# A change to a kernel

A Trainium2 kernel in raw Bass. Each change is traced through the code before it is run; then its result is given, and at the end why.

## The inputs

From the reference program:

~~~python
kernel_name = 'mk_decoder_preln_d2_seqx_r8_105e98'
~~~

The reference program's inputs, by name, type and shape:

~~~text
x: float32 [16, 128, 256]
ctx_1024: float32 [16, 128, 128]
mask_BxS2_bf1: bool [16, 128]
L0_attn_Wqkv: float32 [768, 256]
L0_attn_Wout: float32 [256, 256]
L0_xattn_Wq: float32 [256, 2048]
L0_xattn_Wk: float32 [128, 2048]
L0_xattn_Wv: float32 [128, 2048]
L0_xattn_Wo: float32 [2048, 256]
L0_xattn_gq: float32 [128]
L0_xattn_gk: float32 [128]
L0_ffn_router_weight: float32 [8, 256]
L0_ffn_sh_gate: float32 [1024, 256]
L0_ffn_sh_up: float32 [1024, 256]
L0_ffn_sh_down: float32 [256, 1024]
L0_ffn_r_gate: float32 [128, 256]
L0_ffn_r_up: float32 [128, 256]
L0_ffn_r_down: float32 [256, 128]
L1_attn_Wq: float32 [256, 256]
L1_attn_bq: float32 [256]
L1_attn_Wk: float32 [256, 64]
L1_attn_bk: float32 [64]
L1_attn_Wv: float32 [256, 64]
L1_attn_bv: float32 [64]
L1_attn_Wo: float32 [256, 256]
L1_attn_bo: float32 [256]
L1_xattn_Wq: float32 [256, 2048]
L1_xattn_Wk: float32 [128, 1024]
L1_xattn_Wv: float32 [128, 1024]
L1_xattn_Wo: float32 [2048, 256]
L1_ffn_gate_w: float32 [1024, 256]
L1_ffn_up_w: float32 [1024, 256]
L1_ffn_down_w: float32 [256, 1024]
~~~

## The kernel

This version passes the check below. Parts that the changes do not touch are left out, as marked.

~~~python
import numpy as np
import concourse.bass as bass
from concourse import mybir
from contextlib import ExitStack
F32 = mybir.dt.float32
BF16 = mybir.dt.bfloat16
F32R = mybir.dt.float32r
I32 = mybir.dt.int32
HIGH_BITS = -(1 << 12)
ALU = mybir.AluOpType
ACT = mybir.ActivationFunctionType
AX = mybir.AxisListType
P = 128
BATCHES = 16
PARTS = ((0, 0), (0, 1), (1, 0))
EMBED = 256
EC = EMBED // P
LN_EPS = 1e-5
NEG = -1e30
def nonneg(count):
    return max(count, 0) if isinstance(count, int) else count
class Chain:
    def __init__(self, engine, sem, per):
        self.engine, self.sem, self.per = engine, sem, per
# ... lines 25 to 42 left out
class Core:
    def __init__(self, nc, ctx):
# ... lines 45 to 62 left out
        self.banks = [ctx.enter_context(nc.psum_tensor(f"bank{n}", [P, 512], F32)) for n in range(8)]
# ... lines 64 to 74 left out
        self.core, self.nc, self.name, self.ctx = core, core.nc, name, ctx
        self.h = self.sbuf("h", [P, EMBED], F32)
        self.hT = self.sbuf("hT", [P, EC, P], F32)
# ... lines 78 to 86 left out
    def sbuf(self, name, shape, dtype=F32):
        return self.ctx.enter_context(self.nc.sbuf_tensor(f"{self.name}_{name}", shape, dtype))
# ... lines 89 to 92 left out
        last = [s.num for s in self.core.semaphores[1 - self.parity]]
# ... lines 94 to 129 left out
        self.core, self.batches = layer.core, batches
# ... lines 131 to 135 left out
        core, columns = self.core, slice(first, first + self.batches)
# ... lines 137 to 148 left out
        core, columns = self.core, slice(first, first + self.batches)
# ... lines 150 to 191 left out
def load_weights(sp, core, n, dram, places=None, parts=2):
# ... lines 193 to 203 left out
def batch_there(b):
    return not isinstance(b, int) or 0 <= b < BATCHES
def causal_attention(nc, core, dram, weights, next_weights, high_weights, low_weights):
# ... lines 207 to 214 left out
    with ExitStack() as ctx:
        layer = Layer(core, n, "causal", ctx)
        sem, sbuf = layer.sem, layer.sbuf
# ... lines 218 to 234 left out
        hT = [layer.hT, place(EC * P, "p (c t) -> p c t", c=EC)]
# ... lines 236 to 250 left out
        bank_h, bank_qk, bank_qkT = core.banks[5:8]
# ... lines 252 to 285 left out
        def _(pool):
# ... lines 287 to 305 left out
            def split_weights(b, s):
# ... lines 307 to 311 left out
                pool.tensor_tensor(slice_of(high_weights, b), part, slice_of(low_weights, b).bitcast(F32),
                                   ALU.subtract).then_inc(weights_split, 1)
# ... lines 314 to 625 left out
def pool_round(pool, scratch, out, step, done):
    step(pool.tensor_tensor(scratch.scaled[:, :], scratch.scaled[:, :], scratch.rounder[:, :], ALU.add))
    step(pool.tensor_tensor(scratch.scaled[:, :], scratch.scaled[:, :], scratch.rounder[:, :], ALU.subtract))
# ... lines 629 to 636 left out
def there(i):
    return not isinstance(i, int) or 0 <= i < TOTAL_GROUPS
# ... lines 639 to 650 left out
def normed_cross_attention(nc, core, dram, next_weights, high_weights, low_weights):
# ... lines 652 to 656 left out
    with ExitStack() as ctx:
        layer = Layer(core, n, "cross1", ctx)
        sem, sbuf = layer.sem, layer.sbuf
# ... lines 660 to 666 left out
        probsT = [sbuf(f"{half}_probsT", [P, PER, P], F32R) for half in ("high", "low")]
        heads = [[sbuf(f"{half}_heads{x}", [P, PER, P], F32R) for half in ("high", "low")] for x in range(2)]
        wo_split = [sbuf(f"{half}_wo", [P, HEADS, EMBED], F32R) for half in ("high", "low")]
        context = [sbuf(f"context{s}", [P, P]) for s in range(2)]
        context_halves = [[sbuf(f"{half}_context{s}", [P, P], F32R) for half in ("high", "low")] for s in range(2)]
        high = [sbuf(f"high{s}", [P, EC + 1, P], F32R) for s in range(2)]
        low = [sbuf(f"low{s}", [P, EC + 1, P], F32R) for s in range(2)]
# ... lines 674 to 702 left out
        def fused_weights(k, half):
            return wo_split[half][:, 2 * k:2 * k + 2, :].rearrange("p h n -> p (h n)")
        def loads(b, s):
            return 16 * ((b - s) // 2 + 1) if isinstance(b, int) else (b - s) * 8 + 16
# ... lines 707 to 721 left out
        def _(pool):
# ... lines 723 to 745 left out
            def low_context(b, s):
                pool.wait_ge(context_high, b + 1)
                pool.tensor_tensor(context_halves[s][1][:, :], context[s][:, :],
                                   context_halves[s][0][:, :].bitcast(F32), ALU.subtract).then_inc(context_low, 1)
            def step(t, s):
                for g in range(GROUPS):
# ... lines 752 to 762 left out
                    if isinstance(i, int) and i == -1:
# ... lines 764 to 766 left out
        def _(act):
# ... lines 768 to 770 left out
            def copy_high(b, s):
                act.wait_ge(layer.hT_filled, b + 1)
                act.wait_ge(q_filled, nonneg(GROUPS * (b - 1)))
                act.wait_ge(k_filled, nonneg(GROUPS * (b - 1)))
                act.activation(high[s][:, :, :], bank_kT[:, 0:EMBED + P].rearrange("p (c t) -> p c t", t=P),
                               ACT.Copy).then_inc(high_ready, 1)
# ... lines 777 to 813 left out
            for k in range(FUSED):
                copy_fused(k)
                if k == TURNED_AFTER:
                    copy_high(0, 0)
            act.wait_ge(small_ready, 1)
            def step(t, s):
                for g in range(GROUPS):
                    i = GROUPS * t + g
                    if g == 1 and batch_there(t + 1) and i > 0:
                        copy_high(t + 1, 1 - s)
# ... lines 824 to 840 left out
        def _(dve):
            def fused_lows(k):
                dve.wait_ge(fused_high, k + 1)
                dve.tensor_tensor(fused_weights(k, 1), fused_banks[k][:, :], fused_weights(k, 0).bitcast(F32),
                                  ALU.subtract).then_inc(fused_low, 1)
# ... lines 846 to 867 left out
            def make_low_heads(i, x):
                dve.wait_ge(heads_high, i + 1)
                dve.tensor_tensor(heads[x][1][:, :, :], four(bank_out), heads[x][0][:, :, :].bitcast(F32),
                                  ALU.subtract).then_inc(heads_low, 1)
            def make_low_probsT(i):
                dve.wait_ge(probsT_high, i + 1)
                dve.tensor_tensor(probsT[1][:, :, :], four(bank_probsT), probsT[0][:, :, :].bitcast(F32), ALU.subtract)\
# ... lines 875 to 883 left out
            def make_low(b, s):
                dve.wait_ge(high_ready, b + 1)
                dve.tensor_tensor(low[s][:, :, :], bank_kT[:, 0:EMBED + P].rearrange("p (c t) -> p c t", t=P),
                                  high[s][:, :, :].bitcast(F32), ALU.subtract).then_inc(halves_ready, 1)
            layer.dve_normalise(dve, 0)
            for k in range(FUSED):
                fused_lows(k)
                if k == TURNED_AFTER:
                    make_low(0, 0)
# ... lines 893 to 900 left out
            def step(t, s):
                for g in range(GROUPS):
# ... lines 903 to 909 left out
                    if g == 1 and batch_there(t + 1) and i > 0:
                        make_low(t + 1, 1 - s)
# ... lines 912 to 929 left out
                    if isinstance(i, int) and i == -1:
# ... lines 931 to 933 left out
        def _(pe):
            pe.wait_ge(core.weights_loaded[n], 16 * WEIGHT_PARTS)
            def turn(bank, sources, filled):
                for j, source in enumerate(sources):
                    last = pe.transpose(bank[:, j * P:(j + 1) * P], source, core.ident[:, :])
                last.then_inc(filled, 1)
            def turn_h(b, s):
                pe.wait_ge(layer.h_ready, b + 1)
                pe.wait_ge(context_loaded[s], loads(b, s))
                pe.wait_ge(kT_ready, nonneg(GROUPS * (b - 1) + 2))
                turn(bank_kT, [layer.h[:, 0:P], layer.h[:, P:2 * P], context[s][:, :]], layer.hT_filled)
            for k in range(FUSED):
# ... lines 946 to 952 left out
                if k == TURNED_AFTER:
                    turn_h(0, 0)
            def add_halves(out, s, chunks, first_column, g):
                jobs = [(c, a, b) for c in chunks for a, b in PARTS]
                for k, (c, a, b) in enumerate(jobs):
                    at = first_column + c % EC * HEADS * D + g * PER * D
                    half = (high, low)[a][s]
                    last = pe.matmul(out, half[:, c, :], split_weights[b][:, at:at + PER * D],
# ... lines 961 to 1019 left out
            def step(t, s):
                for g in range(GROUPS):
# ... lines 1022 to 1029 left out
                    if turned_h is not None:
                        turn_h(t + 1, 1 - s)
# ... lines 1032 to 1047 left out
def pair_there(p):
    return not isinstance(p, int) or 0 <= p < PAIRS
# ... lines 1050 to 1052 left out
INTER = 1024
GATE_UP_JOBS, TURNED_EARLY = 2 * EC * INTER // 512, 4
def gate_up_job(k):
    return k % (2 * EC) // EC, k % EC, k // (2 * EC)
def job_source(weights, k, i):
    w, c, half = gate_up_job(k)
    at = w * EC * INTER + (4 * half + i) * EMBED + c * P
    return weights[:, at:at + P]
def job_target(split, k):
    w, c, half = gate_up_job(k)
    at = w * EC * INTER + c * INTER + half * 512
    return split[:, at:at + 512]
def masked_cross_attention(nc, core, dram, next_weights, quantised_h, split):
# ... lines 1066 to 1068 left out
    BOTH = 2
# ... lines 1070 to 1076 left out
    with ExitStack() as ctx:
        layer = Layer(core, n, "cross4", ctx)
        sem, sbuf = layer.sem, layer.sbuf
# ... lines 1080 to 1091 left out
        wo_split = [sbuf(f"{half}_wo", [P, HEADS, EMBED], F32R) for half in ("high", "low")]
        areas = [region[:, k * JOBS * P:(k + 1) * JOBS * P] for k in range(6)]
        qT, probs, probsT = ([four(a) for a in areas[2 * k:2 * k + 2]] for k in range(3))
        heads = [[sbuf(f"{half}_heads{x}", [P, JOBS, P], F32R) for half in ("high", "low")] for x in range(2)]
        hT = [[sbuf(f"{half}_hT{s}", [P, EC, BOTH, P], F32R) for half in ("high", "low")] for s in range(2)]
# ... lines 1097 to 1109 left out
        scratch = [Scratch(layer, f"weights{k}", SLICE) for k in range(2)]
# ... lines 1111 to 1122 left out
        bank_q, bank_h, bank_scores = core.banks[0], core.banks[1], core.banks[2:4]
# ... lines 1124 to 1130 left out
        high_ready, low_ready = sem("high_ready"), sem("low_ready")
# ... lines 1132 to 1142 left out
        FUSED_BANKS = (0, 2, 3, 4, 5, 6, 7, 0, 2, 3, 4, 5, 6, 7, 4, 5)
        TURNED_AFTER = (2, 5)
        FIRST_LAID = 2
        def fused_weights(k, half):
            if k < FUSED_QK:
                c, g = k // HEADS_PER_BANK, k % HEADS_PER_BANK
                return wqk_split[half][:, c, g * 512:(g + 1) * 512]
            h = (k - FUSED_QK) * 2
            return wo_split[half][:, h:h + 2, :].rearrange("p h n -> p (h n)")
        def pair_ahead(p):
            return pair_there(p) and (not isinstance(p, int) or BOTH * p < QUANTISED_AHEAD)
        def loads(p, s):
            return 16 * ((p - s) // 2 + 1) if isinstance(p, int) else (p - s) * 8 + 16
# ... lines 1156 to 1175 left out
        def _(pool):
# ... lines 1177 to 1186 left out
            def round_h(q, part):
# ... lines 1188 to 1192 left out
                elif part == 1:
                    pool.wait_ge(h_round_chain, base + 1)
                    pool.tensor_tensor(scaled[:, :], scaled[:, :], rounder[:, :], ALU.subtract)\
# ... lines 1196 to 1223 left out
        def _(act):
# ... lines 1225 to 1230 left out
            def copy_hT(b, p, s, k):
# ... lines 1232 to 1234 left out
                act.activation(contextT[s][:, k, :], bank_h[:, EMBED:EMBED + P], ACT.Copy)
                act.activation(hT[s][0][:, :, k, :], bank_h[:, 0:EMBED].rearrange("p (c t) -> p c t", c=EC),
# ... lines 1237 to 1313 left out
        def _(dve):
# ... lines 1315 to 1317 left out
            dve.tensor_scalar(key_bias[:, :], core.mask[:, :], 1.0, -NEG, ALU.subtract, ALU.mult)\
# ... lines 1319 to 1359 left out
            def make_low_hT(b, s, k):
                dve.wait_ge(high_ready, b + 1)
                dve.tensor_tensor(hT[s][1][:, :, k, :], bank_h[:, 0:EMBED].rearrange("p (c t) -> p c t", c=EC),
                                  hT[s][0][:, :, k, :].bitcast(F32), ALU.subtract).then_inc(low_ready, 1)
            for k in range(FUSED):
                dve.wait_ge(fused_high, k + 1)
                dve.tensor_tensor(fused_weights(k, 1), core.banks[FUSED_BANKS[k]][:, :],
                                  fused_weights(k, 0).bitcast(F32), ALU.subtract).then_inc(fused_low, 1)
                if k in TURNED_AFTER:
                    make_low_hT(TURNED_AFTER.index(k), 0, TURNED_AFTER.index(k))
            def make_low_heads(i, x):
                dve.wait_ge(heads_high, i + 1)
                dve.tensor_tensor(heads[x][1][:, :, :], four(bank_out), heads[x][0][:, :, :].bitcast(F32),
                                  ALU.subtract).then_inc(heads_low, 1)
# ... lines 1374 to 1385 left out
            def scale_slice(b, k):
                if isinstance(b, int) and b == 0:
# ... lines 1388 to 1399 left out
            def make_low_late_weights():
                for k in range(TURNED_EARLY):
                    dve.wait_ge(turned_high, k + 1)
                    dve.tensor_tensor(job_target(split[1], k), core.banks[k][:, :], job_target(split[0], k).bitcast(F32),
                                      ALU.subtract).then_inc(turned_low, 1)
# ... lines 1405 to 1447 left out
        def _(pe):
            pe.wait_ge(core.weights_loaded[n], 16 * WEIGHT_PARTS)
            def fuse(k):
                if FUSED_BANKS[k] in FUSED_BANKS[:k]:
                    pe.wait_ge(fused_low, max(j for j in range(k) if FUSED_BANKS[j] == FUSED_BANKS[k]) + 1)
                bank = core.banks[FUSED_BANKS[k]]
                if k < FUSED_QK:
                    c, g = k // HEADS_PER_BANK, k % HEADS_PER_BANK
                    for j in range(HEADS_PER_BANK):
                        h = g * HEADS_PER_BANK + j
                        last = pe.matmul(bank[:, j * P:(j + 1) * P], wqT[:, h, c * P:(c + 1) * P], wkT[:, h // SHARE, :],
                                         start=True, stop=True)
                else:
                    for j in range(2):
                        h = (k - FUSED_QK) * 2 + j
                        last = pe.matmul(bank[:, j * EMBED:(j + 1) * EMBED], wvT[:, h // SHARE, :], wo[:, h, :],
                                         start=True, stop=True)
                last.then_inc(fused_filled, 1)
            def turn(bank, sources, filled):
                for j, source in enumerate(sources):
                    last = pe.transpose(bank[:, j * P:(j + 1) * P], source, core.ident[:, :])
                last.then_inc(filled, 1)
            def turn_h(b, p, s, k):
                pe.wait_ge(layer.h_ready, b + 1)
                if k == 0:
                    pe.wait_ge(keys_loaded[s], loads(p, s))
                pe.wait_ge(low_ready, nonneg(b))
                turn(bank_h, [layer.h[:, 0:P], layer.h[:, P:2 * P], keys[s][:, k, :]], layer.hT_filled)
            for k in range(FUSED):
                fuse(k)
                if k in TURNED_AFTER:
                    turn_h(TURNED_AFTER.index(k), 0, 0, TURNED_AFTER.index(k))
            def project_q(i, p, s, g):
                if i == 0:
                    pe.wait_ge(fused_low, 8)
                if g == 0:
                    pe.wait_ge(low_ready, BOTH * (p + 1))
                pe.wait_ge(qT_ready, nonneg(i))
                jobs = [(c, a, b) for c in range(EC) for a, b in PARTS]
                for j in range(PER):
                    h = g * PER + j
                    for m, (c, a, b) in enumerate(jobs):
                        last = pe.matmul(bank_q[:, j * BOTH * P:(j + 1) * BOTH * P],
                                         wqk_split[b][:, c, h * D:(h + 1) * D],
                                         hT[s][a][:, c, :, :].rearrange("p b t -> p (b t)"),
# ... lines 1493 to 1534 left out
            def turn_late_weights(jobs):
                pe.wait_ge(slice_rounded, -(-2 * EC * INTER // SLICE))
                pe.wait_ge(low_ready, BATCHES)
# ... lines 1538 to 1543 left out
            def step(t, s):
                for g in range(GROUPS):
# ... lines 1546 to 1551 left out
                    if g in (2, 5) and pair_there(t + 1) and i > 0:
                        k = (g - 2) // 3
                        turn_h(BOTH * (t + 1) + k, t + 1, 1 - s, k)
# ... lines 1555 to 1567 left out
def gated_mlp(nc, core, dram, next_weights):
    n = 2
    INTER, EXPERTS = 1024, 8
    TILES = INTER // P + 1
    QUAD = 4
# ... lines 1573 to 1578 left out
    with ExitStack() as ctx:
        layer = Layer(core, n, "mlp", ctx)
        sem, sbuf = layer.sem, layer.sbuf
        region = core.region[n % 2]
        split_weights = [sbuf(f"{name}_weights", [P, ROUTER_AT], F32R) for name in ("high", "low")]
# ... lines 1584 to 1587 left out
        hT = [sbuf(f"{name}_hT", [P, EC, QUAD * P], F32R) for name in ("high", "low")]
# ... lines 1589 to 1591 left out
        halves = [[sbuf(f"{name}_inner{s}", [P, QUAD * P], F32R) for name in ("high", "low")] for s in range(2)]
# ... lines 1593 to 1595 left out
        gap, ratio, both, share, weight_half = (sbuf(f"router{k}", [P, QUAD]) for k in range(5))
        bank_h, bank_y = core.banks[0:2], core.banks[6:8]
        bank_gate, bank_up = [core.banks[2], core.banks[4]], [core.banks[3], core.banks[5]]
        weights_high, weights_low = sem("weights_high"), sem("weights_low")
        high_ready, low_ready = sem("high_ready"), sem("low_ready")
# ... lines 1601 to 1609 left out
        def of_tile(weights, k):
            return weights[:, k * PER_TILE:(k + 1) * PER_TILE]
# ... lines 1612 to 1625 left out
        def _(pool):
            def low_inner(i):
                pool.wait_ge(inner_high, i + 1)
                pool.wait_ge(tile_down, downs(i - 2))
                pool.tensor_tensor(halves[i % 2][1][:, :], inner[i % 2][:, :],
                                   halves[i % 2][0][:, :].bitcast(F32), ALU.subtract).then_inc(inner_low, 1)
# ... lines 1632 to 1645 left out
        def _(act):
# ... lines 1647 to 1652 left out
            def high_h(q):
                for c in range(EC):
                    act.wait_ge(layer.hT_filled, EC * q + c + 1)
                    act.wait_ge(tile_filled, TILES * q)
                    act.activation(hT[0][:, c, :], bank_h[c][:, :], ACT.Copy).then_inc(high_ready, 1)
# ... lines 1658 to 1670 left out
            def copy_strips(q):
                act.wait_ge(strips_filled, q + 1)
                act.wait_ge(logits_filled, q)
                act.activation(strip_logits[:, :], bank_h[0][0:STRIP, :], ACT.Copy).then_inc(strips_copied, 1)
# ... lines 1675 to 1691 left out
        def _(dve):
            share_step = Chain(dve, share_chain, 3)
            tail_step = Chain(dve, layer.tail_chain, STATISTICS_STEPS)
            def low_weights(k):
                dve.wait_ge(weights_high, k + 1)
                dve.tensor_tensor(of_tile(split_weights[1], k), of_tile(region, k),
                                  of_tile(split_weights[0], k).bitcast(F32), ALU.subtract).then_inc(weights_low, 1)
            def normalise(q, j):
# ... lines 1700 to 1703 left out
                dve.tensor_scalar(h[:, j, :], core.batch_x(b), core.column(core.mean, b), core.column(core.rstd, b),
                                  ALU.subtract, ALU.mult).then_inc(layer.h_ready, 1)
            def low_h(q):
                for c in range(EC):
                    dve.wait_ge(high_ready, EC * q + c + 1)
                    dve.tensor_tensor(hT[1][:, c, :], bank_h[c][:, :], hT[0][:, c, :].bitcast(F32), ALU.subtract)\
                       .then_inc(low_ready, 1)
# ... lines 1711 to 1720 left out
            def best_two(q):
                dve.wait_ge(logits_filled, q + 1)
                dve.wait_ge(gap_ready, q)
                for j in range(QUAD):
                    last = dve.max(top[:, j, :], bank_h[1][:, j * EXPERTS:(j + 1) * EXPERTS])
# ... lines 1726 to 1728 left out
                dve.tensor_tensor(gap[:, :].unsqueeze(2), top[:, :, 1:2], top[:, :, 0:1], ALU.subtract)\
# ... lines 1730 to 1738 left out
            def add_routed(q):
                dve.wait_ge(tile_down, downs(TILES * q))
                dve.wait_ge(layer.x_updated, QUAD * q)
                for j in range(QUAD):
                    dve.scalar_tensor_tensor(x_routed[:, j, :], y_of(bank_h, j), weight_half[:, j:j + 1],
# ... lines 1744 to 1769 left out
            dve.tensor_tensor(router_side(1), router, router_side(0).bitcast(F32), ALU.subtract)
# ... lines 1771 to 1798 left out
        def _(pe):
            def turn_h(q):
                pe.wait_ge(routed_added, QUAD * q)
                for c in range(EC):
                    for j in range(QUAD):
                        pe.wait_ge(layer.h_ready, QUAD * q + j + 1)
                        last = pe.transpose(bank_h[c][:, j * P:(j + 1) * P], h[:, j, c * P:(c + 1) * P],
                                            core.ident[:, :])
                    last.then_inc(layer.hT_filled, 1)
            def route_strips(q):
                pe.wait_ge(low_ready, EC * (q + 1))
# ... lines 1810 to 1812 left out
                jobs = [(half, c) for half in range(2) for c in range(EC)]
                for m, (half, c) in enumerate(jobs):
                    last = pe.matmul(bank_h[0][0:STRIP, :], router_sides[:, c, :], hT[half][:, c, :],
                                     start=(m == 0), stop=(m == len(jobs) - 1))
                last.then_inc(strips_filled, 1)
            def add_strips(q):
# ... lines 1819 to 1821 left out
                for j in range(QUAD):
                    last = pe.matmul(bank_h[1][:, j * EXPERTS:(j + 1) * EXPERTS], strip_logits[:, j * P:(j + 1) * P],
                                     strips_to_experts[:, :], start=True, stop=True)
                last.then_inc(logits_filled, 1)
            def gate_and_up(i, k):
# ... lines 1827 to 1830 left out
                for which, bank in enumerate((bank_gate[i % 2], bank_up[i % 2])):
                    for m, (c, a, b) in enumerate(jobs):
                        at = k * PER_TILE + (which * EC + c) * P
                        last = pe.matmul(bank[:, :], split_weights[b][:, at:at + P], hT[a][:, c, :],
                                         start=(m == 0), stop=(m == len(jobs) - 1))
                last.then_inc(tile_filled, 1)
            def down(q, k):
# ... lines 1838 to 1844 left out
                for j in range(QUAD):
                    for m, (a, b) in enumerate(PARTS):
# ... lines 1847 to 1850 left out
                        last = pe.matmul(y_of(bank_h if k == 0 else bank_y, j),
# ... lines 1852 to 1855 left out
            turn_h(0)
            for q in range(QUADS):
# ... lines 1858 to 1866 left out
                if q + 1 < QUADS:
                    turn_h(q + 1)
# ... lines 1869 to 1871 left out
def grouped_attention(nc, core, dram, next_weights):
# ... lines 1873 to 1881 left out
    with ExitStack() as ctx:
        layer = Layer(core, n, "grouped", ctx)
        sem, sbuf = layer.sem, layer.sbuf
# ... lines 1885 to 1941 left out
        def _(pool):
# ... lines 1943 to 1968 left out
            def step(t, s):
# ... lines 1970 to 1978 left out
                if isinstance(t, int) and t == -1:
# ... lines 1980 to 1982 left out
        def _(act):
# ... lines 1984 to 2025 left out
            def copy_hT(b):
                act.wait_ge(layer.hT_filled, b + 1)
                act.wait_ge(v_filled, nonneg(b))
                act.activation(layer.hT[:, :, :], bank_misc[:, 0:EMBED].rearrange("p (c t) -> p c t", c=EC),
# ... lines 2030 to 2045 left out
            def step(t, s):
# ... lines 2047 to 2049 left out
                if batch_there(t + 2) and not (isinstance(t, int) and t == -2):
# ... lines 2051 to 2066 left out
                if isinstance(t, int) and t == -2:
# ... lines 2068 to 2076 left out
                if isinstance(t, int) and t == 1:
# ... lines 2078 to 2080 left out
        def _(dve):
            heads_step = Chain(dve, heads_chain, 1)
            tail_step = Chain(dve, layer.tail_chain, STATISTICS_STEPS)
            def row_maxima(b, s, c, pair):
                dve.wait_ge(scores_filled, GROUPS * b + SLOTS * c + 2 * pair + 2)
                if isinstance(b, int) and b == 0 and c == 0 and pair == 0:
# ... lines 2087 to 2126 left out
            def step(t, s):
# ... lines 2128 to 2143 left out
                if isinstance(t, int) and t == -1:
                    left.dve(dve, LEFT_BY_QUAD)
                if isinstance(t, int) and t == 1:
# ... lines 2147 to 2150 left out
        def _(pe):
# ... lines 2152 to 2192 left out
            def weigh_values(b, s, c):
                pe.wait_ge(probs_ready, GROUPS * b + SLOTS * (c + 1))
                if c == 0:
                    if isinstance(b, int) and b == 0:
# ... lines 2197 to 2203 left out
            def project(wt, first_column):
                for m in range(EC):
                    for c in range(EC):
                        last = pe.matmul(bank_misc[:, first_column + m * P:first_column + (m + 1) * P],
                                         wt[:, c, m * P:(m + 1) * P], layer.hT[:, c, :],
                                         start=(c == 0), stop=(c == EC - 1))
                return last
            def project_keys_and_queries(b):
                pe.wait_ge(layer.hT_ready, b + 1)
                pe.wait_ge(headsT_ready, nonneg(b - 2))
                project(wk, 0)
                project(wq, EMBED).then_inc(q_filled, 1)
            def project_values(b):
                out = bank_misc[:, EMBED:EMBED + GROUPS * D]
                for c in range(EC):
                    last = pe.matmul(out, layer.hT[:, c, :], wv[:, c, :], start=(c == 0), stop=(c == EC - 1))
# ... lines 2220 to 2225 left out
            def turn_h(b):
                pe.wait_ge(layer.h_ready, b + 1)
                for c in range(EC):
                    last = pe.transpose(bank_misc[:, c * P:(c + 1) * P], layer.h[:, c * P:(c + 1) * P],
                                        core.ident[:, :])
                last.then_inc(layer.hT_filled, 1)
# ... lines 2232 to 2244 left out
            def step(t, s):
# ... lines 2246 to 2271 left out
                if batch_there(t + 2):
                    turn_h(t + 2)
                if isinstance(t, int) and t == -2:
# ... lines 2275 to 2283 left out
def mx_mlp(nc, core, dram, out, quantised_h, split):
    n = 5
    TILES = INTER // P
    HALVES = INTER // 512
    WEIGHT_JOBS = 3 * EC * INTER // 512
    SCALE_STEPS = 5
    VERY_LAST, PIECES = BATCHES - 1, 2
    PIECE = INTER // HALVES // PIECES
    TILES_A_PIECE = PIECE // P
    with ExitStack() as ctx:
        layer = Layer(core, n, "mx", ctx)
        sem, sbuf = layer.sem, layer.sbuf
        raw = core.region[n % 2]
# ... lines 2297 to 2303 stand in the diff
        normed_ready = sem("normed_ready")
        shift = sbuf("shift", [P, BATCHES])
        silu = [sbuf(f"silu{j}", [P, 512]) for j in range(HALVES)]
        inner_q = [sbuf(f"inner_q{s}", [P, INTER]) for s in range(2)]
        last_innerT = sbuf("last_innerT", [P, TILES, P])
        innerT = [sbuf(f"{half}_innerT", [P, TILES, P], F32R) for half in ("high", "low")]
        down_split = [sbuf(f"{half}_down", [P, TILES, EMBED], F32R) for half in ("high", "low")]
        result = [sbuf(f"result{s}", [P, EMBED]) for s in range(2)]
        bank_h, bank_turn, bank_y = core.banks[0], core.banks[5:7], core.banks[7]
        bank_gate, bank_up = [core.banks[1], core.banks[3]], [core.banks[2], core.banks[4]]
        weight_banks = [core.banks[k] for k in (5, 6, 7, 3)]
        last_banks = [bank_turn[1], bank_h]
# ... lines 2316 to 2318 left out
        weights_filled, weights_ready, weights_low = sem("weights_filled"), sem("weights_ready"), sem("weights_low")
        shift_ready, high_ready, low_ready = sem("shift_ready"), sem("high_ready"), sem("low_ready")
        half_filled, silu_ready, inner_ready = sem("half_filled"), sem("silu_ready"), sem("inner_ready")
# ... lines 2322 to 2329 left out
        def late(t):
            return QUANTISED_AHEAD + t - 2 if isinstance(t, int) and 2 <= t < 2 + BATCHES - QUANTISED_AHEAD else None
# ... lines 2332 to 2350 left out
        def _(pool):
            inner_step = Chain(pool, round_chain, 2 * HALVES)
# ... lines 2353 to 2357 left out
            def round_inner(b, s):
                inner_step.start(b)
                pool.wait_ge(innerT_filled, nonneg(HALVES * (b - 1)))
                for j in range(HALVES if b != VERY_LAST else HALVES - 1):
                    pool.wait_ge(inner_scaled, HALVES * b + j + 1)
# ... lines 2363 to 2371 left out
        def _(act):
# ... lines 2373 to 2377 left out
            def fetch_h(b):
                if isinstance(b, int) and b >= QUANTISED_AHEAD:
# ... lines 2380 to 2382 left out
            def turned_to_sbuf(jobs):
                for k in jobs:
                    act.wait_ge(weights_filled, k - TURNED_EARLY + 1)
                    if k < GATE_UP_JOBS:
                        act.activation(job_target(split[0], k), weight_banks[k - TURNED_EARLY][:, :], ACT.Copy)\
                           .then_inc(weights_ready, 1)
                    else:
                        m = 2 * (k - GATE_UP_JOBS)
                        act.activation(w_down[:, m:m + 2, :].rearrange("p i n -> p (i n)"), bank_turn[k % 2][:, :],
                                       ACT.Copy).then_inc(weights_ready, 1)
            def copy_high_down():
                act.wait_ge(weights_ready, WEIGHT_JOBS - TURNED_EARLY)
                for m in range(0, TILES, 2):
                    act.activation(down_split[0][:, m:m + 2, :], w_down[:, m:m + 2, :], ACT.Copy).then_inc(down_high, 1)
            def silu_of_gate(i, j):
                act.wait_ge(half_filled, i + 1)
                act.wait_ge(inner_ready, nonneg(i - HALVES + 1))
                act.activation(silu[j][:, :], bank_gate[j][:, :], ACT.Silu).then_inc(silu_ready, 1)
            def copy_innerT(b, j):
                act.wait_ge(innerT_filled, HALVES * b + j + 1)
                act.wait_ge(layer.y_filled, nonneg(b))
# ... lines 2404 to 2413 stand in the diff
                first = TILES // HALVES + TILES_A_PIECE * k
                act.activation(last_innerT[:, first:first + TILES_A_PIECE, :],
                               last_banks[k][:, 0:PIECE].rearrange("p (i t) -> p i t", t=P),
                               ACT.Copy).then_inc(last_copied, 1)
            fetch_h(0)
            def step(t, s):
                if isinstance(t, int) and t == 1:
                    turned_to_sbuf(range(TURNED_EARLY, GATE_UP_JOBS))
                for j in range(HALVES):
                    if batch_there(t - 1):
# ... lines 2424 to 2436 stand in the diff
                    fetch_h(t + 1)
                if isinstance(t, int) and t == 1:
                    copy_high_down()
            batches(act, step)
        @block.vector
        def _(dve):
            inner_step = Chain(dve, scale_chain, SCALE_STEPS * HALVES)
# ... lines 2444 to 2454 left out
            def scale_inner(i, j):
                dve.wait_ge(inner_rounded, nonneg(i - HALVES + 1))
                dve_scale(dve, core, bank_gate[j][:, :], scratch[j], inner_step, inner_scaled)
            def round_last_half():
                dve.wait_ge(inner_scaled, HALVES * BATCHES)
                dve.wait_ge(innerT_filled, HALVES * (VERY_LAST - 1))
                for k in range(PIECES):
                    part = slice(k * PIECE, (k + 1) * PIECE)
                    blocks = slice(k * PIECE // BLOCK, (k + 1) * PIECE // BLOCK)
                    scaled, rounder = scratch[1].scaled[:, part], scratch[1].rounder[:, part]
                    dve.tensor_tensor(scaled, scaled, rounder, ALU.add).then_inc(last_chain, 1)
                    dve.wait_ge(last_chain, 2 * k + 1)
                    dve.tensor_tensor(scaled, scaled, rounder, ALU.subtract).then_inc(last_chain, 1)
                    dve.wait_ge(last_chain, 2 * k + 2)
                    dve.tensor_tensor(inner_q[VERY_LAST % 2][:, 512 + k * PIECE:512 + (k + 1) * PIECE]
                                      .rearrange("p (b k) -> p b k", k=BLOCK),
# ... lines 2471 to 2480 stand in the diff
                dve.tensor_tensor(result[s][:, :], bank_y[:, 0:EMBED], core.batch_x(b), ALU.add)\
                   .then_inc(result_ready, 1)
            left.dve(dve, LEFT_BY_PAIR)
            def make_low_weights():
                for k in range(TURNED_EARLY, GATE_UP_JOBS):
                    dve.wait_ge(weights_ready, k - TURNED_EARLY + 1)
                    dve.tensor_tensor(job_target(split[1], k), weight_banks[k - TURNED_EARLY][:, :],
                                      job_target(split[0], k).bitcast(F32), ALU.subtract).then_inc(weights_low, 1)
            def make_low_down():
                for k in range(WEIGHT_JOBS - GATE_UP_JOBS):
                    dve.wait_ge(down_high, k + 1)
                    dve.tensor_tensor(down_split[1][:, 2 * k:2 * k + 2, :].rearrange("p i n -> p (i n)"),
                                      w_down[:, 2 * k:2 * k + 2, :].rearrange("p i n -> p (i n)"),
                                      down_split[0][:, 2 * k:2 * k + 2, :].rearrange("p i n -> p (i n)").bitcast(F32),
                                      ALU.subtract).then_inc(down_low, 1)
            def make_low_innerT(b, j):
                dve.wait_ge(innerT_ready, HALVES * b + j + 1)
                dve.tensor_tensor(innerT[1][:, 4 * j:4 * j + 4, :], bank_turn[j].rearrange("p (i t) -> p i t", i=4),
                                  innerT[0][:, 4 * j:4 * j + 4, :].bitcast(F32), ALU.subtract).then_inc(innerT_low, 1)
            def step(t, s):
                if isinstance(t, int) and t == 1:
                    make_low_weights()
                    dve.wait_ge(left.rstd_ready, 1)
                    dve.scalar_tensor_tensor(shift[:, LEFT_BY_PAIR:], core.mean[:, LEFT_BY_PAIR:], -1.0,
                                             core.rstd[:, LEFT_BY_PAIR:], ALU.mult, ALU.mult).then_inc(shift_ready, 1)
                if late(t) is not None:
                    scale_h(late(t))
                if batch_there(t - 1):
                    inner_step.start(t - 1)
# ... lines 2510 to 2529 stand in the diff
                    make_low_down()
            batches(dve, step)
        @block.tensor
        def _(pe):
            def turn_weights(jobs):
                for k in jobs:
                    for i in range(4):
                        last = pe.transpose(weight_banks[k - TURNED_EARLY][:, i * P:(i + 1) * P], job_source(raw, k, i),
                                            core.ident[:, :])
                    last.then_inc(weights_filled, 1)
            def turn_down(jobs):
                for k in jobs:
                    pe.wait_ge(weights_ready, k - TURNED_EARLY - 1)
                    for i in range(4):
                        tile, c = 2 * (k - GATE_UP_JOBS) + i // EC, i % EC
                        at = 2 * EC * INTER + c * INTER + tile * P
# ... lines 2546 to 2558 stand in the diff
                pe.wait_ge(inner_rounded, HALVES * b + j + 1)
                pe.wait_ge(innerT_low, nonneg(HALVES * (b - 1) + j + 1))
                for m in range(4 * j, 4 * j + 4):
                    last = pe.transpose(bank_turn[j][:, m % 4 * P:(m % 4 + 1) * P], inner_q[s][:, m * P:(m + 1) * P],
                                        core.ident[:, :])
                last.then_inc(innerT_filled, 1)
            def turn_h(b):
                pe.wait_ge(low_ready, nonneg(b))
                pe.wait_ge(layer.h_ready, b + 1)
                for c in range(EC):
                    last = pe.transpose(bank_h[:, c * P:(c + 1) * P], layer.h[:, c * P:(c + 1) * P], core.ident[:, :])
                last.then_inc(layer.hT_filled, 1)
            def down(b):
                pe.wait_ge(result_ready, nonneg(b))
                for m in range(TILES):
                    if m % 4 == 0:
                        pe.wait_ge(innerT_low, HALVES * b + m // 4 + 1)
# ... lines 2576 to 2585 left out
            def last_batch(s):
                half = TILES // HALVES
                def tiles_of(k):
                    return range(half + TILES_A_PIECE * k, half + TILES_A_PIECE * (k + 1))
                def turn_piece(k):
                    pe.wait_ge(last_rounded, k + 1)
                    pe.wait_ge(innerT_low, HALVES * VERY_LAST)
# ... lines 2593 to 2598 left out
                pe.wait_ge(innerT_ready, HALVES * VERY_LAST + 1)
                down_tiles(range(half // 2))
                turn_piece(0)
                down_tiles(range(half // 2, half))
# ... lines 2603 to 2606 left out
                last.then_inc(layer.y_filled, 1)
            def step(t, s):
                if t - 2 == VERY_LAST:
                    down(t - 3)
                    last_batch(s)
                    return
                for j in range(HALVES):
# ... lines 2614 to 2630 stand in the diff
def evens_first(a):
    return a.reshape(*a.shape[:-1], -1, 8, 2).swapaxes(-1, -2).reshape(a.shape)
def rotary_tables(tokens, head_dim):
    f32 = np.float32
    inverse = f32(1.0) / f32(10000.0) ** (np.arange(0, head_dim, 2, dtype=f32) / f32(head_dim))
    angles = np.outer(np.arange(tokens, dtype=f32), inverse)
    angles = np.concatenate([angles, angles], axis=-1).astype(f32)
# ... lines 2638 to 2682 left out
def build(nc, core_inputs, out):
    with ExitStack() as ctx:
        core = Core(nc, ctx)
        weights = [core_inputs[f"weights_{n}"] for n in range(6) if f"weights_{n}" in core_inputs]
        setup(nc, core, core_inputs["x"], core_inputs["identity"], weights, core_inputs)
        with nc.sbuf_tensor("high_weights", [P, SPLIT_COLUMNS], F32R) as high_weights, \
                nc.sbuf_tensor("low_weights", [P, SPLIT_COLUMNS], F32R) as low_weights, \
                nc.sbuf_tensor("weights_odd_values", [P, 6144], F32) as core.region_of_values:
            with nc.sbuf_tensor("weights_odd_early", [P, 6144], F32) as core.region[1]:
                causal_attention(nc, core, core_inputs, weights[0], weights[1], high_weights, low_weights)
            normed_cross_attention(nc, core, core_inputs, weights[2], high_weights, low_weights)
        with nc.sbuf_tensor("weights_odd_late", [P, 6144], F32) as core.region[1]:
            gated_mlp(nc, core, core_inputs, weights[3])
            grouped_attention(nc, core, core_inputs, weights[4])
            with nc.sbuf_tensor("quantised_h", [P, BATCHES * EMBED], F32) as quantised_h, \
# ... lines 2698 to 2700 left out
                masked_cross_attention(nc, core, core_inputs, weights[5], quantised_h, split)
# ... lines 2702 to 2726 left out
~~~

## The check

Each version is built for the chip and then run in the instruction-level simulator with its race detector on. The run must end, and the outputs must be finite and agree with the reference within bounds. A version can fail by a data race, a semaphore race, a deadlock, NaN or inf, wrong values, a read of memory that it has not written, or a refusal by the build. The simulator fills memory that was never written with NaN and refuses most reads of bytes that still belong to an earlier tile.

## Change 1, to the kernel above

~~~diff
--- before.py
+++ after.py
@@ -2297,7 +2297,7 @@
         w_down = core.region[1 - n % 2][:, 0:EC * INTER].rearrange("p (i n) -> p i n", i=TILES)
         w_gate, w_up = ([w[:, k * EC * INTER:(k + 1) * EC * INTER].rearrange("p (c n) -> p c n", c=EC) for w in split]
                         for k in range(2))
-        hT = [sbuf(f"{name}_hT", [P, EC, P], F32R) for name in ("high", "low")]
+        hT = [[sbuf(f"{half}_hT{s}", [P, EC, P], F32R) for half in ("high", "low")] for s in range(2)]
         scratch = [Scratch(layer, f"inner{j}", INTER // HALVES) for j in range(HALVES)]
         scratch_h = Scratch(layer, "h", EMBED)
         normed = sbuf("normed", [P, EMBED])
@@ -2404,10 +2404,10 @@
                 place = last_innerT if b == VERY_LAST else innerT[0]
                 act.activation(place[:, 4 * j:4 * j + 4, :], bank_turn[j].rearrange("p (i t) -> p i t", i=4),
                                ACT.Copy).then_inc(innerT_ready, 1)
-            def copy_high(b):
+            def copy_high(b, s):
                 act.wait_ge(layer.hT_filled, b + 1)
-                act.wait_ge(half_filled, nonneg(HALVES * b))
-                act.activation(hT[0][:, :, :], bank_h[:, 0:EMBED].rearrange("p (c t) -> p c t", c=EC), ACT.Copy)\
+                act.wait_ge(half_filled, nonneg(HALVES * (b - 1)))
+                act.activation(hT[s][0][:, :, :], bank_h[:, 0:EMBED].rearrange("p (c t) -> p c t", c=EC), ACT.Copy)\
                    .then_inc(high_ready, 1)
             def copy_last_piece(k):
                 act.wait_ge(last_turned, k + 1)
@@ -2424,13 +2424,16 @@
                         silu_of_gate(HALVES * (t - 1) + j, j)
                     if batch_there(t - 2) and (t - 2, j) != (VERY_LAST, 1):
                         copy_innerT(t - 2, j)
+                    if j == 0 and batch_there(t) and not (isinstance(t, int) and t == 0):
+                        copy_high(t, s)
                 if t - 2 == VERY_LAST:
                     for k in range(PIECES):
                         copy_last_piece(k)
                 if isinstance(t, int) and t == 1:
                     turned_to_sbuf(range(GATE_UP_JOBS, WEIGHT_JOBS))
-                if batch_there(t):
-                    copy_high(t)
+                if isinstance(t, int) and t in (0, BATCHES):
+                    if batch_there(t):
+                        copy_high(t, s)
                 if late(t + 1) is not None:
                     normalise(late(t + 1))
                 if batch_there(t + 1):
@@ -2471,10 +2474,10 @@
                                       scaled.rearrange("p (b k) -> p b k", k=BLOCK),
                                       scratch[1].scale[:, blocks].unsqueeze(2)
                                       .to_broadcast([P, PIECE // BLOCK, BLOCK]), ALU.mult).then_inc(last_rounded, 1)
-            def make_low(b):
+            def make_low(b, s):
                 dve.wait_ge(high_ready, b + 1)
-                dve.tensor_tensor(hT[1][:, :, :], bank_h[:, 0:EMBED].rearrange("p (c t) -> p c t", c=EC),
-                                  hT[0][:, :, :].bitcast(F32), ALU.subtract).then_inc(low_ready, 1)
+                dve.tensor_tensor(hT[s][1][:, :, :], bank_h[:, 0:EMBED].rearrange("p (c t) -> p c t", c=EC),
+                                  hT[s][0][:, :, :].bitcast(F32), ALU.subtract).then_inc(low_ready, 1)
             def add_to_x(b, s):
                 dve.wait_ge(layer.y_filled, b + 1)
                 dve.wait_ge(stored[s], nonneg(16 * (b // 2) if isinstance(b, int) else (b - s) * 8))
@@ -2510,20 +2513,20 @@
                     for j in range(HALVES):
                         i = HALVES * (t - 1) + j
                         gate(i, j)
-                        if j == 1 and batch_there(t):
-                            make_low(t)
                         if j == 1 and batch_there(t - 2):
                             make_low_innerT(t - 2, j)
                         scale_inner(i, j)
                         if j == 0 and batch_there(t - 2):
                             make_low_innerT(t - 2, j)
+                        if j == 0 and batch_there(t):
+                            make_low(t, s)
                         if j == 0 and batch_there(t - 3):
                             add_to_x(t - 3, 1 - s)
                     if t - 1 == VERY_LAST:
                         add_to_x(t - 2, s)
                         round_last_half()
                 elif batch_there(t):
-                    make_low(t)
+                    make_low(t, s)
                 if t - 3 == VERY_LAST:
                     add_to_x(t - 3, 1 - s)
                 if isinstance(t, int) and t == 1:
@@ -2546,13 +2549,13 @@
                         last = pe.transpose(bank_turn[k % 2][:, i * P:(i + 1) * P], raw[:, at:at + P], core.ident[:, :])
                     last.then_inc(weights_filled, 1)
             turn_weights((4, 5))
-            def project(b, j):
+            def project(b, s, j):
                 pe.wait_ge(low_ready, b + 1)
                 pe.wait_ge(scale_chain, nonneg(SCALE_STEPS * (HALVES * (b - 1) + j) + 4))
                 jobs = [(c, x, y) for c in range(EC) for x, y in PARTS]
                 for bank, weights in ((bank_gate[j], w_gate), (bank_up[j], w_up)):
                     for m, (c, x, y) in enumerate(jobs):
-                        last = pe.matmul(bank[:, :], hT[x][:, c, :], weights[y][:, c, j * 512:(j + 1) * 512],
+                        last = pe.matmul(bank[:, :], hT[s][x][:, c, :], weights[y][:, c, j * 512:(j + 1) * 512],
                                          start=(m == 0), stop=(m == len(jobs) - 1))
                 last.then_inc(half_filled, 1)
             def turn_inner(b, s, j):
@@ -2614,17 +2617,19 @@
                     if isinstance(t, int) and t == 1 and j == 1:
                         pe.wait_ge(weights_low, GATE_UP_JOBS - TURNED_EARLY)
                     if batch_there(t - 1):
-                        project(t - 1, j)
+                        project(t - 1, 1 - s, j)
                     if j == 0 and batch_there(t - 3) and t - 3 != VERY_LAST:
                         if isinstance(t, int) and t == 3:
                             pe.wait_ge(down_low, WEIGHT_JOBS - GATE_UP_JOBS)
                         down(t - 3)
+                    if isinstance(t, int) and t == 2 and j == 0:
+                        pe.wait_ge(weights_ready, WEIGHT_JOBS - TURNED_EARLY)
                     if batch_there(t - 2):
                         turn_inner(t - 2, s, j)
+                    if j == 0 and batch_there(t):
+                        turn_h(t)
                 if isinstance(t, int) and t == 1:
                     turn_down(range(GATE_UP_JOBS, WEIGHT_JOBS))
-                if batch_there(t):
-                    turn_h(t)
                 if isinstance(t, int) and t == 0:
                     turn_weights((6, 7))
             batches(pe, step)
~~~

### Trace

1. The hunks, in order.
 - `hT` becomes `hT[s][half]`: four F32R buffers of [P, EC, P], where there were two.
 - `copy_high(b, s)` writes `hT[s][0]`, and its `half_filled` wait drops from `HALVES * b` to `HALVES * (b - 1)`.
 - On ACT, `copy_high(t, s)` moves into j == 0 for t ≥ 1. The old place keeps t = 0.
 - `make_low(b, s)` works on `hT[s]`. On DVE it moves from j == 1, before `scale_inner`, to j == 0, after `make_low_innerT`.
 - `project(b, s, j)` reads `hT[s]`.
 - On PE, `turn_h(t)` moves into j == 0, and a wait `weights_ready >= WEIGHT_JOBS - TURNED_EARLY` is added at t == 2.

2. Parity. `add_to_x(t - 3, 1 - s)` uses `(b - s) * 8`, which needs the passed value to be b's parity, so s = t mod 2. `copy_high(t, s)`, `make_low(t, s)` and `project(t - 1, 1 - s, j)` then give batch b the slot b mod 2 everywhere. Batch 0 uses slot 0 (project at t = 1, 1 - s = 0), batch 1 slot 1, batch 15 slot 1 (project at t = 16, 1 - 0). Each slot's high half is written by ACT and its low half by DVE before `pe.wait_ge(low_ready, b + 1)` lets PE read. No slot is read unwritten.

3. Is the weaker `half_filled` wait enough? `copy_high(t)` overwrites slot t mod 2, last read by `project(t - 2)`. That projection's two increments bring `half_filled` to 2(t - 1), and the wait is `HALVES * (t - 1)`.
 - t = 1: the wait is 0, a fresh slot.
 - t = 2: the wait is 2, both halves of batch 0 done.
 - t = 15: the wait is 28, batch 13 done.
 The increment sits on the last matmul, and the Trainium skill's TensorE page says matmuls complete in program order. The DVE write of `hT[s][1]` waits `high_ready >= t + 1`, hence follows that copy and the same projections. Exact, with no slack needed.

4. `bank_h` is still single (bank 0). `turn_h(t)` waits `low_ready >= t`, so `make_low(t - 1)` has read it, and `make_low(t - 1)` followed `copy_high(t - 1)`. ACT then waits `hT_filled >= t + 1` and DVE waits `high_ready >= t + 1`, so PE, ACT and DVE take the bank in turn. In the last batch `last_banks[1]` is `bank_h` again; `project(15, ...)` already waited `low_ready >= 16` on PE. No collision.

5. Trip t = 0. PE: only `turn_h(0)`, then `turn_weights((6, 7))`, the old order. ACT: the j == 0 branch is refused for t = 0, and `t in (0, BATCHES)` issues `copy_high(0, 0)`, then `fetch_h(1)`. DVE: the `elif` gives `make_low(0, 0)`. One increment each.

6. Trip t = 1. PE: `project(0, 0, 0)` fills banks 1 and 2; `turn_h(1)` needs `low_ready >= 1` (step 0) and `h_ready >= 2`, which `fetch_h(1)` at the end of ACT step 0 serves; its body is partly left out. ACT runs `turned_to_sbuf(4..7)`, `silu_of_gate(0, 0)`, `copy_high(1, 1)`, `silu_of_gate(1, 1)`, then jobs 8 to 11. DVE runs `make_low_weights`, gate 0, scale 0, `make_low(1, 1)`, gate 1. PE at j = 1 waits `weights_low >= 4`, served at the head of DVE step 1 from ACT's first four copies. `turn_down` waits `weights_ready` 3, 4, 5, 6, all reachable. No cycle.

7. What did the old place of `turn_h(1)` order? Formerly `copy_high(1)` came after ACT's copies of jobs 8 to 11, so PE's later `low_ready >= 2` also implied that banks 5 and 6 had been read out. Now `copy_high(1)` precedes them. Could `turn_inner(0, 0, 0)` overwrite bank 5 while ACT still copies job 10? The new line `pe.wait_ge(weights_ready, WEIGHT_JOBS - TURNED_EARLY)` waits for 12 - 4 = 8, the total of ACT's increments (4 + 4), and stands right before `turn_inner` at t = 2. Bank 6 at j = 1 comes after it. The DVE readers of banks 5 and 6 were jobs 4 and 5, covered by `weights_low >= 4`. The lost ordering is replaced. t = 2 must be a plain integer there; `batches` is left out, but the neighbouring integer test `t == 3` shows that the prologue goes that far.

8. Middle trip, t = 6 (s = 0), for deadlock.
 - PE: project(5,0), down(3), turn_inner(4,0), turn_h(6), project(5,1), turn_inner(4,1).
 - ACT: silu(10), copy_innerT(4,0), copy_high(6), silu(11), copy_innerT(4,1), then fetch_h(7).
 - DVE: gate 10, scale 10, make_low_innerT(4,0), make_low(6), add_to_x(3), gate 11, make_low_innerT(4,1), scale 11.
 `turn_h(6)` needs `low_ready >= 6` and `h_ready >= 7`, both from step 5. `copy_innerT(4,0)` needs `y_filled >= 4`, from down(3), earlier on PE. down(3) needs `result_ready >= 3`, from `add_to_x(2)` in DVE step 5, and innerT_low of batch 3, also step 5. `scale_inner(10, 0)` needs `inner_rounded >= 9`, Pool's rounding of half 8, scaled in step 5. The three queues ask in one order, so every wait is fed by an earlier item.

9. Same-engine hazard on DVE. The VectorE page says an unwaited read after a write may be stale unless an operation lies between. Removing `make_low` from j == 1 leaves `gate(1, 1)` directly before `scale_inner(1, 1)` at t = 1. Does `scale_inner` need a filler? At j == 0 the unchanged code already puts `gate(i, 0)` directly before `scale_inner(i, 0)` through the same functions, differing only by j, under the race detector. The bodies of `gate` and `dve_scale` are left out, but the adjacency is not new to them. `make_low` itself shares no operand with either neighbour.

10. Last trips. t = 16: `batch_there(16)` is false, so no turn, copy or low; the ACT tail test with t = BATCHES is refused inside as well. PE still does project(15, slot 1), down(13), turn_inner(14). t = 17: `last_batch` as before. Counts end at 16 for `hT_filled`, `high_ready` and `low_ready`, each raised by one engine in order, so no wait can be met by a different increment.

11. `layer.h` is single. The ACT fetch of batch t + 1 stays at the end of step t, after `copy_high(t)` waited `hT_filled >= t + 1` on that queue, so the transposes have read it. Operands keep dtype, shape and engine: ACT and DVE read PSUM and write SBUF, and F32R operands feed the matmul as before. Names `high_hT0` to `low_hT1` are distinct. Growth is 2 × 2 × 128 × 4 = 2048 bytes per partition; the total cannot be formed from the printed lines.

12. Weighing. No fault was found. The riskiest new access is `turn_inner` writing banks 5 and 6 at t = 2 while ACT may still be copying the down weights; the added `weights_ready` wait for 8 closes it. The slot reuse is closed by `half_filled >= HALVES * (b - 1)`. What stays open is space and the unseen layer boundary. The forecast is a pass.

Verdict before the run: it passes the check (chance of passing: 86 in 100).

### Result

The version passed the check.

## Why change 1 passed

A near version failed with a data race:

~~~text
PsumBankConflict: PSUM bank conflict (core 0): PE WRITE(bank5) and the earlier Activation READ(bank5) both use PSUM bank 5, partitions 0-31, and nothing orders them: the earlier instruction is Activation instruction #2004 and engine PE is only synchronized with Activation instructions through #2003.
Prior Instruction I-22965 : ACT Activation wait:S[layer_odd_15]>=7 out=[dt.float32@weights_even_set+1024:[[10240, 128], [1, 512]]] in=[dt.float32@bank5_set:[[512, 128], [1, 512]], 0, 1, 0] func=ActivationFunctionType.Copy  update:S[layer_odd_16]++1
[cut]
~~~

From that version to this one:

~~~diff
--- before.py
+++ after.py
@@ -2623,4 +2623,6 @@
                             pe.wait_ge(down_low, WEIGHT_JOBS - GATE_UP_JOBS)
                         down(t - 3)
+                    if isinstance(t, int) and t == 2 and j == 0:
+                        pe.wait_ge(weights_ready, WEIGHT_JOBS - TURNED_EARLY)
                     if batch_there(t - 2):
                         turn_inner(t - 2, s, j)
~~~

The fragile place is bank 5 at t = 2. Before the change, ACT issued `copy_high(1)` after `turned_to_sbuf(range(GATE_UP_JOBS, WEIGHT_JOBS))`, so `pe.wait_ge(low_ready, b + 1)` in batch 1's projection also told PE that jobs 8 to 11 had been read out. The change moves `copy_high(1, s)` ahead of those copies and that order is lost.

The added `pe.wait_ge(weights_ready, WEIGHT_JOBS - TURNED_EARLY)` waits for 12 - 4 = 8, all of ACT's increments, just before the first `turn_inner`.

The near version lacks only these two lines. Its message names a PE write against ACT's read of bank 5. The wait for 7 fits `k - TURNED_EARLY + 1` at k = 10, and offset 1024 fits m = 4 in `w_down`. PE was synchronized only through #2003: the last wait of `turn_down`, 11 - 4 - 1 = 6, covers job 9, so job 10 (#2004) stays open. The PE instruction is not printed in full; it is likely the first transpose of `turn_inner(0, s, 0)`.

The rule comes from the message and the Trainium skill's PSUM page: two engines on one bank and quadrant need an order.

The trace in hindsight. The forecast was right. Step 7 decided it: it asked about `turn_inner(0, 0, 0)` and job 10 in bank 5, the very pair of bank and job that the near version's message shows, and closed it with the wait for 8. 

Step 9 rested on left-out bodies of `gate` and `dve_scale`; step 6 on the partly left-out `fetch_h`; step 7 guessed from `t == 3` that t = 2 is a plain integer. The near version's failure without the guarded wait and this version's pass with it together bear that guess out, since the wait has to execute to order the pair. The pass settles the doubts on space and on the layer boundary for the simulator; no chip run is shown.

To carry over. When a turn or copy is moved earlier in a software pipeline, list which unrelated PSUM reads its old place on the queue had ordered for another engine, and check that a wait that covers the last of those reads, directly or through another engine, stands before the bank's next write.
